# A change to a kernel

A Trainium2 kernel in raw Bass. Each change is traced through the code before it is run; then its result is given, and at the end why.

## The inputs

From the reference program:

~~~python
kernel_name = 'mk_macaron_d2_jaxref_r8_7416b0'
~~~

The reference program's inputs, by name, type and shape:

~~~text
L0_attn_x: float32 [4, 1024, 128]
L0_attn_Wq: float32 [128, 128]
L0_attn_bq: float32 [128]
L0_attn_Wk: float32 [128, 128]
L0_attn_bk: float32 [128]
L0_attn_Wv: float32 [128, 128]
L0_attn_bv: float32 [128]
L0_attn_Wo: float32 [128, 128]
L0_attn_bo: float32 [128]
L0_attn_projection: float32 [16, 32, 8]
L0_ffn_expert_sel: float32 [32, 128]
L0_ffn_keys: float32 [32, 128, 64]
L0_ffn_values: float32 [32, 64, 128]
L1_attn_P_q: float32 [16, 128, 64]
L1_attn_P_k: float32 [16, 128, 64]
L1_attn_P_v: float32 [16, 128, 64]
L1_attn_P_o: float32 [16, 128, 64]
L1_ffn_Wg: float32 [128, 8]
L1_ffn_W1: float32 [8, 128, 512]
L1_ffn_b1: float32 [8, 512]
L1_ffn_W2: float32 [8, 512, 128]
L1_ffn_b2: float32 [8, 128]
~~~

## The kernel

This version passes the check below. Parts that the changes do not touch are left out, as marked.

~~~python
from contextlib import ExitStack
from dataclasses import dataclass
from typing import Callable
import concourse.bass as bass
from concourse import mybir
F32 = mybir.dt.float32
F32R = mybir.dt.float32r
BF16 = mybir.dt.bfloat16
I32 = mybir.dt.int32
U32 = mybir.dt.uint32
ALU = mybir.AluOpType
ACT = mybir.ActivationFunctionType
AX = mybir.AxisListType
P = 128
BATCH, SEQ = 4, 1024
T = BATCH * SEQ
NT = T // P
BT = 4
BLK = BT * P
NB = T // BLK
LN_EPS = 1e-5
E0, F0, TOP0 = 32, 64, 4
# ... lines 23 to 28 left out
E1, F1 = 8, 512
# ... lines 30 to 41 left out
ROWS = E1 * REGION + BLK
# ... lines 43 to 53 left out
def build(nc, I, out):
# ... lines 55 to 66 left out
    xh = sb("xh", [P, T], F32R)
    xl = sb("xl", [P, T], F32R)
# ... lines 69 to 85 left out
    later = sb("later", [P, T], F32, later_mem)
    later_mem.close()
    spare_sets_room = sb("spare_sets_room", [P, T], F32R)
    gate = sb("gate", [P, NT, 32], F32)
    ident = sb("ident", [P, P], F32)
    before = sb("before", [P, P], BF16)
# ... lines 92 to 95 left out
    sel32 = sb("sel32", [P, E0], F32)
# ... lines 97 to 116 left out
    psum = top.enter_context(nc.psum_tensor("psum", [P, 8, BLK], F32))
    def bank(k):
        return psum[:, k, :]
    def tiles(k):
        return psum[:, k, :].rearrange("p (t d) -> p t d", t=BT)
    def blk(i, n=BLK):
        return bass.ds(i * n, n)
# ... lines 124 to 131 left out
    spare_v, spare_p = sb("spare_v", [P, 1], F32), sb("spare_p", [P, 1], F32)
    def apart(e, spare):
        return e.tensor_tensor(spare[:], spare[:], spare[:], ALU.mult)
    LN_STEPS = 15
    def ln_step(e, i, k, step, xn_ready, nt=BT):
# ... lines 137 to 187 left out
    def split_dve(dve, S):
        def low(i):
            dve.wait_ge(S["xh_done"], i + 1)
            dve.tensor_tensor(xl[:, blk(i)], bank(i % 2), xh[:, blk(i)].bitcast(F32), ALU.subtract
                              ).then_inc(S["xl_done"], 1)
# ... lines 193 to 203 left out
    def split_pe(pe, S, beside=None):
# ... lines 205 to 254 left out
    f_dnh, f_dnl, f_dn = wreg[:, 2, :], wreg[:, 3, :], w32[:, 2, :]
# ... lines 256 to 261 left out
    def setup():
# ... lines 263 to 270 left out
        S = {n: sem("op_" + n) for n in names}
# ... lines 272 to 275 left out
        gtok, left = choice_rooms()
# ... lines 277 to 280 left out
        with nc.Block() as block:
# ... lines 282 to 306 left out
            def _(pool):
# ... lines 308 to 352 left out
                def low(i):
                    pool.wait_ge(S["xT_out"], i + 1)
                    pool.wait_ge(S["xh_done"], i + 1)
                    pool.tensor_tensor(xl[:, blk(i)], xT[:, blk(i)], xh[:, blk(i)].bitcast(F32), ALU.subtract)
                def rest_of(k, part, parts):
                    hi, lo, w = weights[k]
                    pool.wait_ge(cast, k + 1)
                    step = w.shape[1] // parts
# ... lines 361 to 373 left out
            def _(pe):
# ... lines 375 to 380 left out
                def logits_of(i):
                    pe.wait_ge(S["xT_out"], i + 1)
                    wait_past(pe, S["gate_in"], i - 1)
                    for t in range(BT):
                        last = pe.matmul(bank(B_L[i % 2])[:, t * E0:(t + 1) * E0], xT[:, blk(i * BT + t, P)], sel32[:],
                                         start=True, stop=True)
                    last.then_inc(S["logit_done"], 1)
                def small_ones():
# ... lines 389 to 399 left out
                    pe.matmul(bank(B_M)[:, BLK // 2:BLK // 2 + E1], mean_of[:], rawG[:], start=True, stop=True).then_inc(tr_done, 1)
# ... lines 401 to 413 left out
                pe.transpose(bank(B_P)[:, 0:E0], rawS[:], ident[0:E0, 0:E0]).then_inc(s_turned, 1)
# ... lines 415 to 426 left out
            def _(act):
                def normalise(i):
                    act.wait_ge(S["set"], i // HALF + 1)
                    wait_past(act, S["xT_done"], i - 1)
                    for t in range(BT):
                        at = i * BT + t
                        last = act.activation(ed[:, i % 2, t, :], x[:, at, :], ACT.Identity, bias=kept_nb[:, at:at + 1],
                                              scale=kept_rs[:, at:at + 1])
                    last.then_inc(S["xn_ready"], 1)
                def copy_xT(i):
                    act.wait_ge(S["xT_done"], i + 1)
                    act.activation(xT[:, blk(i)], bank(B_X[i % 2]), ACT.Copy).then_inc(S["xT_out"], 1)
                    act.activation(xh[:, blk(i)], bank(B_X[i % 2]), ACT.Copy).then_inc(S["xh_done"], 1)
                def squash(i):
                    act.wait_ge(S["logit_done"], i + 1)
                    wait_past(act, S["gate_set"], i - 1)
                    act.activation(gtok[i % 2][:, :, 0:E0], bank(B_L[i % 2])[:, 0:P].rearrange("p (t e) -> p t e", t=BT), ACT.Sigmoid
                                   ).then_inc(S["gate_in"], 1)
                def round_weights(k, load, count):
                    hi, lo, w = weights[k]
                    act.wait_ge(load, 16 * count)
                    act.activation(hi, w, ACT.Copy).then_inc(cast, 1)
                def little_ones():
                    act.wait_ge(wp_done, 2)
                    act.activation(pbd, bank(B_P), ACT.Copy).then_inc(wp_out, 1)
                    act.activation(turned_w, bank(B_W)[:, 0:2 * P], ACT.Copy).then_inc(wp_out, 1)
                    act.activation(b_cols, bcol[:, 1:2].to_broadcast([P, P]), ACT.Copy).then_inc(wp_out, 1)
                    act.wait_ge(tr_done, 1)
                    act.activation(b1c[:], bank(B_M)[:, 0:NF1], ACT.Copy)
                    act.activation(b2c[:], bank(B_M)[:, NF1:NF1 + E1], ACT.Copy).then_inc(a_hi, 1)
                def fold(k):
                    act.wait_ge(folded, k + 1)
                    if k < 2:
                        src = bank((B_V, B_W)[k])
                        act.activation(raw_fold[:, k, :], src, ACT.Copy).then_inc(fold_raw, 1)
                        act.activation((wkp, wqp)[k][:, 0], src, ACT.Copy).then_inc(fold_out, 1)
# ... lines 463 to 472 left out
                act.activation(sel32[:], bank(B_P)[:, 0:E0], ACT.Copy).then_inc(s_set, 1)
# ... lines 474 to 491 left out
            def _(dve):
                n = 0
                def then(ins):
                    nonlocal n
                    n += 1
                    ins.then_inc(S["step"], 1)
                    dve.wait_ge(S["step"], n)
# ... lines 499 to 504 left out
                def choose(k):
                    dve.wait_ge(S["gate_in"], k + 1)
                    choose_gates(dve, k, S, gtok[k % 2], left[k % 2])
                dve.memset(spare_v[:], 0.0).then_inc(zeroed, 1)
                dve.wait_ge(zeroed, 1)
                for a in range(2):
                    last = dve.memset(gtok[a][:, :, E0:], FILL)
                last.then_inc(S["filled"], 1)
                dve.wait_ge(S["filled"], 1)
# ... lines 514 to 521 left out
                for k in range(NB):
                    choose(k)
                    if k == 6:
                        dve.wait_ge(tr_done, 1)
                        dve.wait_ge(a_hi, 1)
                        dve.tensor_tensor(wg_centred[:], rawG[:], bank(B_M)[:, BLK // 2:BLK // 2 + E1], ALU.subtract)
    top8 = sb("top8", [P, BT, 8], F32)
    GW = E0 + 8 - TOP0
    FILL = -1.0
    def product3(pe, dst, wh, wl, i, start=True, stop=True):
        pe.matmul(dst, wh, xl[:, blk(i)], start=start, stop=False)
        pe.matmul(dst, wl, xh[:, blk(i)], start=False, stop=False)
        return pe.matmul(dst, wh, xh[:, blk(i)], start=False, stop=stop)
    def wait_past(e, semaphore, count):
        if not isinstance(count, int) or count > 0:
            e.wait_ge(semaphore, count)
    def choice_rooms():
# ... lines 539 to 558 stand in the diff
    run, place = sb("run", [P, (E1 + 1) * 2 * BT], F32), sb("place", [P, E1, 2 * BT], F32)
    taken, shift = sb("taken", [P, E1], F32), sb("shift", [P, E1], F32)
# ... lines 561 to 565 left out
    N = NT * E1
    L, G = (own[:, k, :].rearrange("p (t e) -> p t e", t=NT) for k in range(2))
    before_all, upto, pos = later[:, 0:1], later[:, 1:1 + 2 * N], later[:, 0:2 * N]
# ... lines 569 to 571 left out
    ends = later[:, 0:(2 * E1 + 1) * NT].rearrange("p (e t) -> p e t", t=NT)[:, :, 0]
    A = later[:, 4 * N:5 * N].rearrange("p (t e) -> p t e", t=NT)
    tmp = later[:, 6 * N:8 * N].rearrange("p (c e t) -> p c e t", c=2, e=E1)
    adj, both, sums, s1, s2 = (later[:, 8 * N + a:8 * N + a + w] for a, w in ((0, 2 * E1), (16, 2 * E1), (32, 2 * NT), (96, NT),
# ... lines 576 to 580 left out
    def choose_step(dve, i, k, S, found):
        four = blk(i, BT)
        if k < COUNT_AT:
            step = S["pick_step"]
            wait_past(dve, step, COUNT_AT * i + k)
        else:
            step = S["place_step"]
            wait_past(dve, step, PLACES * i + k - COUNT_AT)
        if k == 0:
            dve.wait_ge(S["logit_done"], i + 1)
# ... lines 591 to 638 left out
        last.then_inc(step, 1)
# ... lines 640 to 644 left out
    def fill_row(act, i, t, S):
# ... lines 646 to 648 left out
        at = i * BT + t
        last = act.activation(row_of(i)[:, t, :, 0:P], x[:, at:at + 1, :].to_broadcast([P, 2, P]), ACT.Identity,
                              bias=kept_nb[:, at:at + 1], scale=kept_rs[:, at:at + 1])
        last.then_inc(S["filled"], 1)
# ... lines 653 to 656 left out
    def send_rows(pool, i, S):
# ... lines 658 to 660 left out
        pool.wait_ge(S["filled"], BT * (i + 1))
        pool.wait_ge(S["tagged"], i + 1)
        apart(pool, spare_p).then_inc(S["spaced"], 1)
# ... lines 664 to 671 left out
    def experts(dve, S):
        n = 0
        def then(ins):
            nonlocal n
            n += 1
            ins.then_inc(S["end_step"], 1)
            dve.wait_ge(S["end_step"], n)
# ... lines 679 to 696 left out
        dve.tensor_copy(expert_of[:], found[:, 0:SPARSE + 2]).then_inc(S["listed"], 1)
# ... lines 698 to 711 left out
        dve.tensor_tensor(pos, pos, bank(2), ALU.add).then_inc(S["sorted"], 1)
# ... lines 713 to 744 left out
    def heads_sems():
        return {n: sem("heads_" + n) for n in ("q_load", "k_load", "v_load", "o_load", "q_scaled", "q_hi", "k_hi", "v_hi",
                                               "o_dealt", "o_turned")}
# ... lines 748 to 766 left out
        act.activation(raw_q, raw_q, ACT.Copy, scale=-LOGIT_SCALE).then_inc(H["q_scaled"], 1)
# ... lines 768 to 786 left out
    MOE_AT = 10
    staged = w32[:, 3, :].rearrange("p (a w n) -> p a w n", a=2, w=2)
    def moe_sems():
        return {"load": [sem(f"moe_load{a}") for a in range(2)], "cast": sem("moe_cast"), "split": sem("moe_split")}
# ... lines 791 to 806 left out
    def gated(ph, nf, up, dn, func, scale):
        names = ["up_done", "g_done", "act_done", "hg_done", "hi_done", "lo_dve", "lo_pool", "dn_done", "oT_ready",
                 "back_done", "added", "xn_ready", "xT_done", "xh_done", "xl_done", "step", "blanked"]
        S = {n: sem(f"{ph}_{n}") for n in names}
        B_UP, B_G, B_OUT, B_BACK, B_XT = (0, 1), (2, 3), (4, 7), 5, 6
# ... lines 812 to 837 left out
        def tensor(pe):
            def up_product(i, j, at, odd):
# ... lines 840 to 842 left out
                product3(pe, bank(B_UP[j % 2]), col(up[0], j), col(up[1], j), i).then_inc(S["up_done"], 1)
# ... lines 844 to 866 left out
            def next_xT(i, first):
                pe.wait_ge(S["xn_ready"], i + 1)
                if not first:
                    pe.wait_ge(S["xl_done"], i)
                for t in range(BT):
                    last = pe.transpose(tiles(B_XT)[:, t, :], xn[:, t, :], ident[:])
                last.then_inc(S["xT_done"], 1)
# ... lines 874 to 886 left out
        def scalar(act):
# ... lines 888 to 893 left out
            def high(i, j, first):
# ... lines 895 to 898 left out
                act.activation(hh[:, j % SLOTS, :], hg[:, j % 2, :], ACT.Copy).then_inc(S["hi_done"], 1)
            def evacuate(i, odd, first):
# ... lines 901 to 903 left out
                act.activation(oT, bank(B_OUT[odd]), ACT.Copy, scale=scale).then_inc(S["oT_ready"], 1)
            def next_high(i):
                act.wait_ge(S["xT_done"], i + 1)
                act.activation(xh[:, blk(i)], bank(B_XT), ACT.Copy).then_inc(S["xh_done"], 1)
# ... lines 908 to 920 left out
        def vector(dve):
# ... lines 922 to 929 left out
            def low(i, j, at):
                n = i * nf + j
                dve.wait_ge(S["hi_done"], n + 1)
                if at >= 1 or j >= SLOTS:
                    dve.wait_ge(S["dn_done"], n - SLOTS + 1)
                dve.tensor_tensor(hl[:, j % SLOTS, :], hg[:, j % 2, :], hh[:, j % SLOTS, :].bitcast(F32),
                                  ALU.subtract).then_inc(S["lo_dve"], 1)
# ... lines 937 to 940 left out
            def normalise(i, k, first):
                if k == 0:
                    dve.wait_ge(S["added"], i + 1)
                if k == LN_STEPS - 1 and not first:
                    dve.wait_ge(S["xT_done"], i)
                ln_step(dve, i, k, S["step"], S["xn_ready"])
            def next_low(i):
                dve.wait_ge(S["xh_done"], i + 1)
                dve.tensor_tensor(xl[:, blk(i)], bank(B_XT), xh[:, blk(i)].bitcast(F32),
                                  ALU.subtract).then_inc(S["xl_done"], 1)
            def one_block(i, at, odd, live=True):
                for j in range(nf):
                    if live:
                        apply_gate(i, j, at, odd)
                        if j >= 1 and by_dve(j - 1):
                            low(i, j - 1, at)
                    for k, first in tail_blocks(i, at, j, AT_ADD):
                        add_residual(k, first)
                    for n in range(LN_STEPS):
                        for k, first in tail_blocks(i, at, j, AT_LN + n // RATE):
                            normalise(k, n, first)
                    for k, first in tail_blocks(i, at, j, AT_LOW):
                        next_low(k)
            all_blocks(dve, one_block)
        def gpsimd(pool):
            def low(i, j, first):
                n = i * nf + j
                pool.wait_ge(S["hi_done"], n + 1)
                if not first or j >= SLOTS:
                    pool.wait_ge(S["dn_done"], n - SLOTS + 1)
                pool.tensor_tensor(hl[:, j % SLOTS, :], hg[:, j % 2, :], hh[:, j % SLOTS, :].bitcast(F32),
                                   ALU.subtract).then_inc(S["lo_pool"], 1)
            def one_block(i, at, odd, live=True):
                for j in range(nf):
                    if live and not by_dve(j):
                        low(i, j, at == 0)
            all_blocks(pool, one_block)
# ... lines 978 to 991 stand in the diff
        EVAC, BACK, ADD, TURN, COPY, LOGIT, ROOT = 2, 2, 3, 4, 4, 5, 4
        NORM = [4] * 3 + [5] * 5
        LATE = nf < NF0
        if LATE:
            PICK, COUNT, PLACE, LAST_COUNT, LAST_PLACE = [7] * 6 + [8] * 5, 13, 14, 9, 10
            FILL, TAG = 7, 8
        else:
            PICK, COUNT, PLACE, LAST_COUNT, LAST_PLACE = [6] * 6 + [7] * 5, 8, 9, 8, 9
            FILL, TAG = 5, 5
# ... lines 1001 to 1009 left out
            return [divmod(n, nf)] if 0 <= n < NB * nf else []
# ... lines 1011 to 1018 stand in the diff
                wait_past(pe, S["hid_done"], n - len(B_UP) + 1)
                product3(pe, bank(B_UP[n % len(B_UP)]), col(up[0], j), col(up[1], j), i).then_inc(S["up_done"], 1)
            def down_product(i, j):
# ... lines 1022 to 1025 left out
                pe.matmul(bank(B_OUT[i % 2]), col(dn, j), hidden[:, n % HID, :], start=(j == 0), stop=(j == nf - 1)
                          ).then_inc(S["dn_done"], 1)
# ... lines 1028 to 1033 stand in the diff
            def turn_x(k):
                pe.wait_ge(S["added"], k + 1)
                for t in range(BT):
                    last = pe.transpose(tiles(B_TURN)[:, t, :], x[:, k * BT + t, :], ident[:])
                last.then_inc(S["xT_done"], 1)
            def logits_of(k):
                pe.wait_ge(S["xT_copied"], k + 1)
                if k >= 1 and not LATE:
                    pe.wait_ge(S["place_step"], PLACES * (k - 1) + 3)
                for t in range(BT):
                    at = RAW_AT + t * E1
                    last = pe.matmul(bank(B_R)[:, at:at + E1], xT[:, t * P:(t + 1) * P], wg_centred[:], start=True, stop=True)
                last.then_inc(S["logit_done"], 1)
            def count(k):
                pe.wait_ge(S["pick_step"], COUNT_AT * (k + 1))
                chosen = m16[:, :, blk(k, BT)].rearrange("p (c e) t -> p e c t", c=2)
                w = 2 * E1 * BT
# ... lines 1051 to 1064 stand in the diff
                    for k in blocks_at(i, j, LOGIT):
                        logits_of(k)
                    for k in blocks_at(i, j, TURN):
# ... lines 1068 to 1074 stand in the diff
            count_all(pe, S)
        def scalar(act):
            def copy_gates(i):
                act.wait_ge(S["g_done"], i + 1)
                wait_past(act, S["hid_done"], (i - 1) * nf)
                act.activation(hg[:, i % 2, :], bank(B_G), ACT.Copy).then_inc(S["g_copied"], 1)
            def evacuate(k):
                act.wait_ge(S["dn_done"], nf * (k + 1))
                wait_past(act, S["back_done"], k)
                act.activation(oT, bank(B_OUT[k % 2]), ACT.Copy, scale=scale).then_inc(S["oT_ready"], 1)
            def copy_xT(k):
# ... lines 1086 to 1096 stand in the diff
                        deviation(act, k, S)
                    for k in blocks_at(i, j, EVAC):
                        evacuate(k)
# ... lines 1100 to 1109 stand in the diff
            act.wait_ge(S["logits_scaled"], 1)
            act.activation(G, L, ACT.Exp).then_inc(S["exp_done"], 1)
        def vector(dve):
            def apply_gates(i, j):
# ... lines 1114 to 1119 left out
                if relu:
# ... lines 1121 to 1124 left out
            def add_residual(k):
                dve.wait_ge(S["back_done"], k + 1)
                xb = x[:, blk(k, BT), :]
                dve.tensor_tensor(xb, xb, tiles(B_TURN), ALU.add).then_inc(S["added"], 1)
# ... lines 1129 to 1134 stand in the diff
                        apply_gates(i, j)
                    for k in last_apart(i, j, PLACE, LAST_PLACE):
                        if LATE and k + 1 < NB:
# ... lines 1138 to 1143 stand in the diff
                    for k in blocks_at(i, j, TAG):
                        tag_rows(dve, k, S)
                    for k in blocks_at(i, j, ADD):
                        add_residual(k)
                    for n in range(NORMS):
                        for k in blocks_at(i, j, NORM[n]):
                            measure_step(dve, k, n, S)
# ... lines 1151 to 1166 stand in the diff
        return Stage(S, tensor, scalar, vector, gpsimd, sync)
    UNROLL = SEQ // BLK
    KVN = P + 1 + HPC
    NORMS = 8
    def measure_step(dve, k, n, S):
        v, y0, z = var[:], rs[:], rt[:]
        y = kept_rs[:, blk(k, BT)]
        if n == 0:
            dve.wait_ge(S["added"], k + 1)
        wait_past(dve, S["step"], NORMS * k + n)
        if n == 3:
            dve.wait_ge(S["root"], k + 1)
        if n == 0:
            apart(dve, spare_v)
            for t in range(BT):
                last = dve.bn_stats(st[:, t, :], x[:, k * BT + t, :])
        elif n == 1:
            apart(dve, spare_v)
# ... lines 1185 to 1200 left out
        last.then_inc(S["step"], 1)
    def deviation(act, k, S):
        act.wait_ge(S["step"], NORMS * k + 2)
# ... lines 1204 to 1210 left out
    def linear_kv():
        names = ("kv_done", "f_done", "biased", "squared", "reduced", "rooted", "n_set", "inv", "spread", "scaled", "f_ready", "cleared",
                 "sums_done", "fin_step", "y_ready", "turned", "kept", "summed", "ks_read", "w_load")
        S = {n: sem(f"a0_{n}") for n in names}
        B_F, B_KV, B_X, B_T = (0, 1, 2), (3, 4), (5, 6), 7
        KVT, FEATS = w0[:, :, 1:3, :].rearrange("p a k n -> p a (k n)"), wkp
        def there(i):
            return 0 <= i < NB
# ... lines 1219 to 1222 left out
        STEPS = NB + UNROLL + 2
# ... lines 1224 to 1227 left out
        with nc.Block() as block:
# ... lines 1229 to 1287 left out
            def _(sp):
# ... lines 1289 to 1292 left out
                sp.wait_ge(S["w_load"], 16 * (P // E0))
            @block.gpsimd
            def _(pool):
                for a in range(2):
                    last = pool.memset(feat_k[a][:, :, :, P:P + 1], 1.0)
                last.then_inc(S["cleared"], 1)
# ... lines 1299 to 1306 left out
            def _(act):
                for i in range(NB):
# ... lines 1309 to 1316 left out
                    act.activation(k_inv[i % 2].rearrange("p t c (h d) -> p (t c h) d", d=HD0),
                                   rn[:].unsqueeze(2).to_broadcast([P, BT * H0, HD0]), ACT.Copy).then_inc(S["spread"], 1)
            @block.vector
            def _(dve):
# ... lines 1321 to 1374 left out
                dve.wait_ge(S["cleared"], 1)
                for i in range(STEPS):
# ... lines 1377 to 1387 left out
                        finish(b)
                    for b in batch_at(i, KEEP):
# ... lines 1390 to 1408 stand in the diff
            @block.tensor
            def _(pe):
# ... lines 1411 to 1421 left out
                def attend(i, k):
# ... lines 1423 to 1425 left out
                    else:
                        wait_past(pe, S["den_step"], 2 * i - 1)
# ... lines 1428 to 1443 left out
                def project(i):
                    pe.wait_ge(S["o_ready"], i + 1)
                    wait_past(pe, S["added"], i)
                    for t in range(BT):
                        last = pe.matmul(tiles(B_Y)[:, t, :], o_cols[:, t * P:(t + 1) * P], wo0[:], start=True, stop=True)
# ... lines 1449 to 1465 stand in the diff
                        features(i, 0)
                    if there(i - 2):
                        turn_wide(i - 2)
                    if there(i):
                        features(i, 1)
                        norms(i)
# ... lines 1472 to 1479 stand in the diff
                    if there(i):
# ... lines 1481 to 1486 left out
            def _(act):
# ... lines 1488 to 1501 left out
                def widen(i):
                    act.wait_ge(S["inv"], i + 1)
                    wait_past(act, S["w_turned"], i)
                    act.activation(r_wide.rearrange("p (g d) -> p g d", d=HD0), rn[:].unsqueeze(2).to_broadcast([P, BT * H0, HD0]),
                                   ACT.Copy).then_inc(S["wide"], 1)
                def normalise(i):
                    act.wait_ge(S["scaled"], i + 1)
                    wait_past(act, S["xT_done"], i)
                    for t in range(BT):
# ... lines 1511 to 1530 stand in the diff
                    if there(i):
                        square(i)
# ... lines 1533 to 1567 stand in the diff
                    dve.wait_ge(S["n_set"], i + 1)
                    dve.wait_ge(S["num_done"], i + 1)
# ... lines 1570 to 1572 left out
                def denominator(i):
                    dve.wait_ge(S["den_done"], i + 1)
                    wait_past(dve, S["d_turned"], i)
                    dve.scalar_tensor_tensor(q_den[:], q_norm[:, i % 2, :], kv_flat[:, i // UNROLL, 1:2], bank(B_DEN), ALU.mult, ALU.add
                                             ).then_inc(S["den_step"], 1)
                    dve.wait_ge(S["den_step"], 2 * i + 1)
                    dve.scalar_tensor_tensor(q_den[:], q_norm[:, i % 2, :], DEN_MIN, q_den[:], ALU.mult, ALU.max).then_inc(S["den_set"], 1)
                    apart(dve, spare_v).then_inc(S["den_step"], 1)
# ... lines 1581 to 1588 left out
                    dve.tensor_tensor(o_cols, q_num[:], bank(B_T), ALU.mult).then_inc(S["o_ready"], 1)
                def add_residual(i):
# ... lines 1591 to 1603 stand in the diff
                    if there(i - 3):
                        add_residual(i - 3)
                        for k in range(2):
                            measure_step(dve, i - 3, k, S)
                    if there(i - 2):
# ... lines 1609 to 1623 stand in the diff
                 "b1_set", "b2_set", "oT_ready", "back_done", "y_out", "spaced", "weight_step", "weighted")
        S = {n: sem(f"{ph}_{n}") for n in names}
        x_load, to_load, y_sent = ([sem(f"{ph}_{n}{a}") for a in range(2)] for n in ("x_load", "to_load", "y_sent"))
        w_now = xh[:].rearrange("p (a k n) -> p a k n", a=2, k=4)
        xb = xl[:, 0:4 * BLK].rearrange("p (a k n) -> p a k n", a=2, k=2)
        x_in = row[:].rearrange("p s c w -> p (s c w)")[:, 0:2 * BLK].rearrange("p (a t d) -> p a t d", a=2, t=BT)
        y_row = ed
        gates = gate[:].rearrange("p t e -> p (t e)")
        hid = [r[:, 0, :], r[:, 1, :], gates[:, 0:BLK], gates[:, BLK:]]
        yT = hg[:, 0, :]
        B_UP, B_OUT, B_BACK, B_XT = (0, 1, 2, 3), (4, 7), 5, 6
# ... lines 1635 to 1639 left out
            def there(self):
                return self.loop or 0 <= self.c < SPARSE
# ... lines 1642 to 1653 left out
        def sync(sp):
            def rows_from(sp, b):
                first = sp.value_load(row_at[0:1, bass.ds(b.n + 1, 1)], min_val=0, max_val=ROWS - BLK)
# ... lines 1657 to 1668 left out
            sp.wait_ge(before["listed"], 1)
# ... lines 1670 to 1672 left out
        def tensor(pe):
            def turn(b):
                pe.wait_ge(x_load[b.odd], 16 * (b.half + 1))
                if b.past(1):
                    pe.wait_ge(S["xl_done"], b.n)
# ... lines 1678 to 1680 left out
            def up(b, j):
# ... lines 1682 to 1684 left out
                if j == 0:
                    pe.wait_ge(S["xl_done"], b.n + 1)
                    pe.wait_ge(S["w_up"], b.n + 1)
                dst, cols = bank(B_UP[j]), slice(j * P, (j + 1) * P)
                high, low = (w_now[:, b.odd, k, cols] for k in (0, 1))
# ... lines 1690 to 1692 left out
            def down(b, j):
# ... lines 1694 to 1699 left out
                high, low = (w_now[:, b.odd, k, cols] for k in (2, 3))
# ... lines 1701 to 1720 left out
            pe.wait_ge(before["sorted"], 1)
            iterations(pe, one)
        def scalar(act):
# ... lines 1724 to 1732 left out
            def high(b, j):
# ... lines 1734 to 1737 left out
                act.activation(hh[:, j, :], hid[j], ACT.Copy).then_inc(S["hi_done"], 1)
# ... lines 1739 to 1745 left out
            def next_high(b):
                act.wait_ge(S["xt_done"], b.n + 1)
                if b.past(2):
                    act.wait_ge(S["up_done"], (b.n - 1) * Q)
                act.activation(xb[:, b.odd, 0], bank(B_XT), ACT.Copy).then_inc(S["xh_done"], 1)
# ... lines 1751 to 1764 left out
        def vector(dve):
            def low(b, j):
                n = b.n * Q + j
                dve.wait_ge(S["hi_done"], n + 1)
                if b.past(1):
                    dve.wait_ge(S["dn_done"], n - Q + 1)
                dve.tensor_tensor(hl[:, j, :], hid[j], hh[:, j, :].bitcast(F32), ALU.subtract
                                  ).then_inc(S["lo_done"], 1)
# ... lines 1773 to 1792 left out
            def next_low(b):
                dve.wait_ge(S["xh_done"], b.n + 1)
                dve.tensor_tensor(xb[:, b.odd, 1], bank(B_XT), xb[:, b.odd, 0].bitcast(F32), ALU.subtract
                                  ).then_inc(S["xl_done"], 1)
# ... lines 1797 to 1846 left out
        S = {n: sem(f"{ph}_{n}") for n in names}
# ... lines 1848 to 1925 left out
    def softmax_diagonal():
        names = ("projected", "out_act", "out_dve", "k_hi", "k_lo", "q_hi", "q_lo", "multiplied", "scored", "mx_done", "diag_in",
                 "exp_done", "own_turned", "arg_set", "all_exp", "inverted", "p_set", "blanked")
        S = {n: sem(f"a1_{n}") for n in names}
# ... lines 1930 to 1990 left out
        with nc.Block() as block:
# ... lines 1992 to 2014 left out
            def _(pe):
# ... lines 2016 to 2084 left out
                pe.wait_ge(S["exp_done"], UNITS * NS)
                turn_own(PER - 1, bank(0)).then_inc(S["own_turned"], 1)
            @block.scalar
            def _(act):
                def copy_out(v):
                    for k, (kind, half) in enumerate(PROJECT):
                        if half == 0:
                            wait_copy(act, v, k, kind)
                            act.activation(copy_of(v, kind, half), bank(project_bank(v, k)), ACT.Copy).then_inc(S["out_act"], 1)
# ... lines 2094 to 2097 left out
                for u in range(UNITS):
                    if u < UNITS - 1:
                        copy_out(u + 1)
                    for n, q in enumerate(ORDER):
                        for a in range(2):
# ... lines 2103 to 2108 left out
                            last.then_inc(S["exp_done"], 1)
# ... lines 2110 to 2112 left out
            def _(dve):
# ... lines 2114 to 2131 left out
                def arguments(b, src):
                    all_t = arg[:, b * QT:(b + 1) * QT, :].rearrange("p (c k) e -> p c k e", k=2)
                    dve.wait_ge(S["exp_done"], (b + 1) * PAIRS * NS)
                    dve.tensor_tensor(all_t, all_t, turned_own(src), ALU.subtract).then_inc(S["arg_set"], 1)
# ... lines 2136 to 2152 left out
                dve.wait_ge(S["exp_done"], UNITS * NS)
# ... lines 2154 to 2163 left out
    ffn = dict(nf=NF0, up=(f_uph, f_upl), scale=0.5)
# ... lines 2165 to 2173 left out
    def gated_and_moe(ph, moe, final, **kind):
        sort = sorted_ffn(ph, **kind)
        experts_of = moe_experts(moe + "e", sort.S)
        combine = moe_combine(moe + "c", experts_of.S, final)
        with nc.Block() as block:
            @block.sync
            def _(sp):
                sort.sync(sp)
                experts_of.sync(sp)
                combine.sync(sp)
            @block.tensor
            def _(pe):
                sort.tensor(pe)
                experts_of.tensor(pe)
                combine.tensor(pe)
            @block.scalar
            def _(act):
                sort.scalar(act)
                experts_of.scalar(act)
                combine.scalar(act)
            @block.vector
            def _(dve):
                sort.vector(dve)
                experts_of.vector(dve)
                combine.vector(dve)
            @block.gpsimd
            def _(pool):
                sort.gpsimd(pool)
                experts_of.gpsimd(pool)
                combine.gpsimd(pool)
    setup()
    end_phase()
    gated_alone("f0", dn=(f_dnh, f_dnl), func=ACT.Relu, **ffn)
    end_phase()
    linear_kv()
# ... lines 2209 to 2215 stand in the diff
    gated_and_moe("a1o", "m1", True, dn=o_dn, relu=False, **heads)
    top.close()
# ... lines 2218 to 2237 left out
~~~

## The check

Each version is built for the chip and then run in the instruction-level simulator with its race detector on. The run must end, and the outputs must be finite and agree with the reference within bounds. A version can fail by a data race, a semaphore race, a deadlock, NaN or inf, wrong values, a read of memory that it has not written, or a refusal by the build. The simulator fills memory that was never written with NaN and refuses most reads of bytes that still belong to an earlier tile. The race detector takes semaphore waits and drains, with what follows from them, as order. Queue order serves between TensorE's matmuls and transposes, except in the row-tile case below; on another engine it does not order a compute instruction's write after an earlier compute instruction's read, whatever the distance. It also counts as data races, when nothing orders them, two engines on one PSUM bank and 32-partition quadrant, reads included; two matmuls from different row tiles of one tiling mode into one bank and quadrant; and two Pool instructions in which different Q7 cores both read or both write the same 16 partitions, the cores being counted from each operand's start partition. A wait on an engine's compute instruction covers its earlier compute instructions. Most reads of SBUF or PSUM bytes last written under another tensor's name are refused, padding included.

## Change 1, to the kernel above

~~~diff
--- before.py
+++ after.py
@@ -539,20 +539,23 @@
         gtok = [r[:, a, 0:BT * GW].rearrange("p (t e) -> p t e", t=BT) for a in range(2)]
         left = [hg[:, a, 0:BT * GW].rearrange("p (t e) -> p t e", t=BT) for a in range(2)]
         return gtok, left
-    def choose_gates(dve, k, S, gtok, left):
-        apart(dve, spare_v)
-        for t in range(BT):
-            last = dve.max(top8[:, t, :], gtok[:, t, 0:E0])
-        last.then_inc(S["max_done"], 1)
-        dve.wait_ge(S["max_done"], k + 1)
-        dve.memset(top8[:, :, TOP0:], FILL).then_inc(S["top_set"], 1)
-        dve.wait_ge(S["top_set"], k + 1)
-        apart(dve, spare_v)
-        for t in range(BT):
-            last = dve.match_replace(left[:, t, :], top8[:, t, :], gtok[:, t, :], 0.0)
-        last.then_inc(S["rest_set"], 1)
-        dve.wait_ge(S["rest_set"], k + 1)
-        dve.tensor_tensor(gate[:, blk(k, BT), :], gtok[:, :, 0:E0], left[:, :, 0:E0], ALU.subtract).then_inc(S["gate_set"], 1)
+    def choose_gates(dve, k, S, gtok, left, parts=(0, 1, 2)):
+        if 0 in parts:
+            apart(dve, spare_v)
+            for t in range(BT):
+                last = dve.max(top8[:, t, :], gtok[:, t, 0:E0])
+            last.then_inc(S["max_done"], 1)
+        if 1 in parts:
+            dve.wait_ge(S["max_done"], k + 1)
+            dve.memset(top8[:, :, TOP0:], FILL).then_inc(S["top_set"], 1)
+            dve.wait_ge(S["top_set"], k + 1)
+            apart(dve, spare_v)
+            for t in range(BT):
+                last = dve.match_replace(left[:, t, :], top8[:, t, :], gtok[:, t, :], 0.0)
+            last.then_inc(S["rest_set"], 1)
+        if 2 in parts:
+            dve.wait_ge(S["rest_set"], k + 1)
+            dve.tensor_tensor(gate[:, blk(k, BT), :], gtok[:, :, 0:E0], left[:, :, 0:E0], ALU.subtract).then_inc(S["gate_set"], 1)
     m16 = sb("m16", [P, 2 * E1, NT], BF16)
     eq, rest = (sb(n, [P, BT, E1], F32) for n in ("eq", "rest"))
     most, top_at = sb("most", [P, BT], F32), sb("top_at", [P, BT], F32)
@@ -978,14 +981,17 @@
         def sync(sp):
             blank_rows(sp, S["blanked"])
         return Stage(S, tensor, scalar, vector, gpsimd, sync)
-    def sorted_ffn(ph, nf, up, dn, relu, scale, load_heads=False):
+    def sorted_ffn(ph, nf, up, dn, relu, scale, first=False):
         names = ("up_done", "g_done", "g_copied", "hid_done", "dn_done", "oT_ready", "back_done", "added", "step", "root", "scaled",
                  "xT_done", "xT_copied", "logit_done", "r_init", "pick_step", "place_step", "counted", "filled", "tagged", "spaced", "all_counted",
-                 "end_step", "logits_scaled", "pos_step", "listed", "sorted", "exp_done")
+                 "end_step", "logits_scaled", "pos_step", "listed", "sorted", "exp_done", "routed", "gate_in", "cleared", "max_done",
+                 "top_set", "rest_set", "gate_set")
         S = {n: sem(f"{ph}_{n}") for n in names}
         S["sent"] = [sem(f"{ph}_sent{a}") for a in range(2)]
-        H = heads_sems() if load_heads else None
-        M = moe_sems() if load_heads else None
+        H, M = (heads_sems(), moe_sems()) if first else (None, None)
+        ROUTE, SQUASH, CHOICE = 9, 10, (11, 12, 13)
+        GATES_AT = nf - 2 if first else nf - 3
+        gtok, left = (r[:, a, 0:BT * GW].rearrange("p (t e) -> p t e", t=BT) for a in range(2))
         B_UP, B_G, B_OUT, B_TURN, B_R = (0, 1, 2), 3, (4, 7), 5, 6
         BEHIND = 2
         xT = ed[:, 0].rearrange("p t d -> p (t d)")
@@ -1011,8 +1017,15 @@
         def col(w, j):
             return w[:, j * P:(j + 1) * P]
         def tensor(pe):
+            def route(i):
+                wait_past(pe, S["xT_copied"], i - 1)
+                for t in range(BT):
+                    last = pe.matmul(bank(B_TURN)[:, t * E0:(t + 1) * E0], later[:, blk(i * BT + t, P)], sel32[:], start=True, stop=True)
+                last.then_inc(S["routed"], 1)
             def gates_of(i):
                 wait_past(pe, S["g_copied"], i)
+                if first:
+                    pe.wait_ge(S["gate_set"], i + 1)
                 spread_gates(pe, bank(B_G), i).then_inc(S["g_done"], 1)
             def up_product(i, j):
                 n = i * nf + j
@@ -1028,6 +1041,8 @@
             def back(k):
                 pe.wait_ge(S["oT_ready"], k + 1)
                 wait_past(pe, S["xT_copied"], k)
+                if first:
+                    pe.wait_ge(S["gate_in"], min(k + 2, NB))
                 for t in range(BT):
                     last = pe.transpose(tiles(B_TURN)[:, t, :], oT[:, t * P:(t + 1) * P], ident[:])
                 last.then_inc(S["back_done"], 1)
@@ -1051,14 +1066,19 @@
                 for a, m in enumerate((before, onesb)):
                     last = pe.matmul(bank(B_R)[:, a * w:(a + 1) * w], m[:], chosen, start=True, stop=True)
                 last.then_inc(S["counted"], 1)
-            gates_of(0)
+            if first:
+                route(0)
             for i in range(PERIODS):
                 for j in range(nf):
                     if i < NB:
                         up_product(i, j)
+                    if i == 0 and j == 2:
+                        gates_of(0)
                     for k, m in behind(i, j):
                         down_product(k, m)
-                    if j == nf - 3 and i < NB - 1:
+                    if first and j == ROUTE and i < NB - 1:
+                        route(i + 1)
+                    if j == GATES_AT and i < NB - 1:
                         gates_of(i + 1)
                     for k in last_apart(i, j, COUNT, LAST_COUNT):
                         count(k)
@@ -1068,7 +1088,7 @@
                         turn_x(k)
                     for k in blocks_at(i, j, BACK):
                         back(k)
-            if load_heads:
+            if first:
                 heads_pe(pe, H)
             pe.wait_ge(S["hid_done"], NB * nf)
             pe.wait_ge(S["g_copied"], NB)
@@ -1086,11 +1106,20 @@
                 act.wait_ge(S["xT_done"], k + 1)
                 wait_past(act, S["logit_done"], k)
                 act.activation(xT, bank(B_TURN), ACT.Copy).then_inc(S["xT_copied"], 1)
+            def squash(i):
+                act.wait_ge(S["routed"], i + 1)
+                wait_past(act, S["gate_set"], i)
+                act.activation(gtok[:, :, 0:E0], bank(B_TURN)[:, 0:P].rearrange("p (t e) -> p t e", t=BT), ACT.Sigmoid
+                               ).then_inc(S["gate_in"], 1)
+            if first:
+                squash(0)
             copy_gates(0)
             for i in range(PERIODS):
                 for j in range(nf):
-                    if load_heads and j == MOE_AT and i < E1:
+                    if first and j == MOE_AT and i < E1:
                         moe_high(act, M, i)
+                    if first and j == SQUASH and i < NB - 1:
+                        squash(i + 1)
                     for k in blocks_at(i, j, COPY):
                         copy_xT(k)
                     for k in blocks_at(i, j, ROOT):
@@ -1100,10 +1129,11 @@
                     for t in range(BT):
                         for k in blocks_at(i, j, FILL + t):
                             fill_row(act, k, t, S)
-                    if j == nf - 2 and i < NB - 1:
+                    if j == GATES_AT + 1 and i < NB - 1:
                         copy_gates(i + 1)
-            if load_heads:
+            if first:
                 act.wait_ge(M["split"], E1)
+                act.wait_ge(S["gate_set"], NB)
                 heads_high(act, H)
                 heads_deal(act, H)
                 heads_turned(act, H)
@@ -1129,6 +1159,15 @@
             dve.tensor_scalar(taken[:], iota[:, 0:E1], float(REGION), None, ALU.mult).then_inc(S["r_init"], 1)
             dve.memset(run[:, 0:1], 0.0).then_inc(S["r_init"], 1)
             dve.wait_ge(S["r_init"], 2)
+            def choose(i, parts=(0, 1, 2)):
+                if 0 in parts:
+                    dve.wait_ge(S["gate_in"], i + 1)
+                    wait_past(dve, S["step"], NORMS * (i - 1))
+                choose_gates(dve, i, S, gtok, left, parts)
+            if first:
+                dve.memset(gtok[:, :, E0:], FILL).then_inc(S["cleared"], 1)
+                dve.wait_ge(S["cleared"], 1)
+                choose(0)
             for i in range(PERIODS):
                 for j in range(nf):
                     if i < NB:
@@ -1138,6 +1177,9 @@
                             dve.wait_ge(S["logit_done"], k + 2)
                         for n in range(COUNT_AT, CHOOSE):
                             choose_step(dve, k, n, S, bank(B_R))
+                    for part, at in enumerate(CHOICE):
+                        if first and j == at and i < NB - 1:
+                            choose(i + 1, (part,))
                     for n in range(COUNT_AT):
                         for k in blocks_at(i, j, PICK[n]):
                             choose_step(dve, k, n, S, bank(B_R))
@@ -1151,16 +1193,16 @@
             experts(dve, S)
             dve.wait_ge(S["step"], NORMS * NB)
             dve.tensor_tensor(L, L, kept_rs[:].unsqueeze(2).to_broadcast([P, NT, E1]), ALU.mult).then_inc(S["logits_scaled"], 1)
-            if load_heads:
+            if first:
                 heads_low(dve, H)
             positions(dve, S)
         def gpsimd(pool):
             for k in range(NB):
-                if load_heads:
+                if first:
                     moe_low(pool, M, k)
                 send_rows(pool, k, S)
         def sync(sp):
-            if load_heads:
+            if first:
                 moe_load(sp, M)
                 sp.wait_ge(S["dn_done"], NB * nf)
                 heads_load(sp, H, S)
@@ -1390,19 +1432,15 @@
                         keep(b)
                     for b in batch_at(i, SPREAD):
                         spread(b)
-    q_xT = later[:, 0:2 * BLK].rearrange("p (a n) -> p a n", a=2)
-    q_gtok = later[:, 2 * BLK:2 * BLK + 4 * BT * GW].rearrange("p (k t e) -> p k t e", k=4, t=BT)
-    q_left = [later[:, 4 * BLK + a * BT * GW:4 * BLK + (a + 1) * BT * GW].rearrange("p (t e) -> p t e", t=BT) for a in range(2)]
     feat_q = [raw_flat[:, a * NCH * BLK:(a + 1) * NCH * BLK].rearrange("p (c n) -> p c n", c=NCH) for a in range(2)]
     q_sq, r_wide, o_cols, q_raw = r[:, 0, :], r[:, 1, :], hg[:, 0, :], hg[:, 1, :]
     def linear_q():
         names = ("q_done", "squared", "nn_done", "rooted", "n_set", "s_done", "relu_done", "num_done", "den_done", "num_set", "den_step",
                  "den_set", "d_turned", "inv", "wide", "w_turned", "o_ready", "y_done", "added", "step", "root", "scaled", "xn_ready",
-                 "xT_done", "xT_out", "xh_done", "low_done", "logit_done", "logit_out", "gate_in", "filled", "max_done", "top_set", "rest_set",
-                 "gate_set")
+                 "xT_done", "xT_out", "xh_done", "xl_done")
         S = {n: sem(f"a0q_{n}") for n in names}
         B_Q, B_S, B_NUM, B_DEN, B_T, B_XT, B_Y = 0, (1, 2), 3, 4, 5, 6, 7
-        STEPS = NB + 5
+        STEPS = NB + 4
         def there(i):
             return 0 <= i < NB
         with nc.Block() as block:
@@ -1449,17 +1487,11 @@
                     last.then_inc(S["y_done"], 1)
                 def next_xT(i):
                     pe.wait_ge(S["xn_ready"], BT * (i + 1))
-                    wait_past(pe, S["logit_out"], i)
+                    wait_past(pe, S["xl_done"], i)
+                    wait_past(pe, S["xT_out"], i)
                     for t in range(BT):
                         last = pe.transpose(tiles(B_XT)[:, t, :], xn[:, t, :], ident[:])
                     last.then_inc(S["xT_done"], 1)
-                def logits_of(i):
-                    pe.wait_ge(S["xT_out"], i + 1)
-                    pe.wait_ge(S["xh_done"], i + 1)
-                    for t in range(BT):
-                        last = pe.matmul(bank(B_XT)[:, t * E0:(t + 1) * E0], q_xT[:, i % 2, t * P:(t + 1) * P], sel32[:],
-                                         start=True, stop=True)
-                    last.then_inc(S["logit_done"], 1)
                 for i in range(STEPS):
                     if there(i):
                         query(i)
@@ -1472,8 +1504,6 @@
                         features(i, 2)
                     if there(i - 2):
                         project(i - 2)
-                    if there(i - 4):
-                        logits_of(i - 4)
                     if there(i - 1):
                         attend(i - 1, 0)
                         attend(i - 1, 1)
@@ -1511,20 +1541,10 @@
                         at = i * BT + t
                         act.activation(xn[:, t, :], x[:, at, :], ACT.Identity, bias=kept_nb[:, at:at + 1],
                                        scale=kept_rs[:, at:at + 1]).then_inc(S["xn_ready"], 1)
-                def copy_xT(i):
+                def next_high(i):
                     act.wait_ge(S["xT_done"], i + 1)
-                    wait_past(act, S["low_done"], i - 1)
-                    act.activation(q_xT[:, i % 2], bank(B_XT), ACT.Copy).then_inc(S["xT_out"], 1)
                     act.activation(xh[:, blk(i)], bank(B_XT), ACT.Copy).then_inc(S["xh_done"], 1)
-                def logits_out(i):
-                    act.wait_ge(S["logit_done"], i + 1)
-                    wait_past(act, S["gate_set"], i - 3)
-                    act.activation(q_gtok[:, i % 4, :, 0:E0], bank(B_XT)[:, 0:P].rearrange("p (t e) -> p t e", t=BT), ACT.Copy
-                                   ).then_inc(S["logit_out"], 1)
-                def squash(i):
-                    both = q_gtok[:, i % 4 - 1:i % 4 + 1].rearrange("p k t e -> p (k t) e")[:, :, 0:E0]
-                    act.wait_ge(S["logit_out"], i + 1)
-                    act.activation(both, both, ACT.Sigmoid).then_inc(S["gate_in"], 2)
+                    act.activation(later[:, blk(i)], bank(B_XT), ACT.Copy).then_inc(S["xT_out"], 1)
                 for i in range(STEPS):
                     if there(i - 2):
                         widen(i - 2)
@@ -1533,35 +1553,21 @@
                         features(i, 0)
                         features(i, 1)
                     if there(i - 4):
-                        copy_xT(i - 4)
+                        next_high(i - 4)
                     if there(i):
                         root(i)
                         features(i, 2)
-                    if there(i - 4):
-                        logits_out(i - 4)
                     if there(i - 3):
                         deviation(act, i - 3, S)
                         normalise(i - 3)
                     if there(i):
                         features(i, 3)
-                    if there(i - 4) and i % 2:
-                        squash(i - 4)
             @block.gpsimd
             def _(pool):
-                def norm(i):
+                for i in range(NB):
                     pool.wait_ge(S["rooted"], i + 1)
                     wait_past(pool, S["den_set"], i - 1)
                     pool.tensor_scalar(q_norm[:, i % 2, :], q_raw, NORM_EPS, None, ALU.add).then_inc(S["n_set"], 1)
-                def low(i):
-                    pool.wait_ge(S["xT_out"], i + 1)
-                    pool.wait_ge(S["xh_done"], i + 1)
-                    pool.tensor_tensor(xl[:, blk(i)], q_xT[:, i % 2], xh[:, blk(i)].bitcast(F32), ALU.subtract
-                                       ).then_inc(S["low_done"], 1)
-                for i in range(STEPS):
-                    if there(i):
-                        norm(i)
-                    if there(i - 4):
-                        low(i - 4)
             @block.vector
             def _(dve):
                 def numerator(i):
@@ -1591,13 +1597,9 @@
                     dve.wait_ge(S["y_done"], i + 1)
                     xb = x[:, blk(i, BT), :]
                     dve.tensor_tensor(xb, xb, tiles(B_Y), ALU.add).then_inc(S["added"], 1)
-                def choose(k):
-                    dve.wait_ge(S["gate_in"], k // 2 * 2 + 2)
-                    dve.wait_ge(S["den_step"], 2 * min(k + 6, NB))
-                    dve.wait_ge(S["step"], NORMS * min(k + 4, NB))
-                    choose_gates(dve, k, S, q_gtok[:, k % 4], q_left[k % 2])
-                last = dve.memset(q_gtok[:, :, :, E0:].rearrange("p k t e -> p (k t) e"), FILL).then_inc(S["filled"], 1)
-                dve.wait_ge(S["filled"], 1)
+                def next_low(i):
+                    dve.wait_ge(S["xh_done"], i + 1)
+                    dve.tensor_tensor(xl[:, blk(i)], bank(B_XT), xh[:, blk(i)].bitcast(F32), ALU.subtract).then_inc(S["xl_done"], 1)
                 for i in range(STEPS):
                     if there(i - 2):
                         inverse(i - 2)
@@ -1609,15 +1611,14 @@
                         quotient(i - 2)
                     if there(i - 3):
                         measure_step(dve, i - 3, 2, S)
+                    if there(i - 4):
+                        next_low(i - 4)
                     if there(i - 3):
                         for k in range(3, NORMS):
                             measure_step(dve, i - 3, k, S)
                     if there(i - 1):
                         numerator(i - 1)
                         denominator(i - 1)
-                    if there(i - 6):
-                        choose(i - 6)
-                choose(NB - 1)
     def moe_experts(ph, before):
         Q = F1 // P
         names = ("up_done", "act_done", "hi_done", "lo_done", "dn_done", "xt_done", "xh_done", "xl_done", "w_up", "w_dn",
@@ -2209,7 +2210,7 @@
     end_phase()
     linear_q()
     end_phase()
-    gated_and_moe("f1", "m0", False, dn=f_dn, relu=True, load_heads=True, **ffn)
+    gated_and_moe("f1", "m0", False, dn=f_dn, relu=True, first=True, **ffn)
     end_phase()
     softmax_diagonal()
     end_phase()
~~~

### Trace

1. The diff in order.
   - `choose_gates` gains `parts`; its body is split in three (top8, gtok, left, gate; max_done, top_set, rest_set, gate_set).
   - `sorted_ffn` takes `first`, seven more semaphores, ROUTE/SQUASH/CHOICE/GATES_AT, and gtok/left in `r`.
   - PE gains `route` into B_TURN (bank 5) from `later` and `sel32`. `gates_of(0)` moves to j == 2, and `gates_of` and `back` gain waits.
   - ACT gains `squash`, a later `copy_gates`, and a `gate_set` wait before `heads_high`.
   - DVE gains the FILL memset and `choose` in parts. Pool and SP change only in name.
   - `linear_q` loses logits, squash and choose, and STEPS becomes NB + 4. `next_xT` gets waits on xl_done and xT_out. ACT `next_high` reads B_XT (bank 6) twice, into xh and `later`. Pool loses `low`; DVE gains `next_low`, which reads bank 6.
   - The f1 call passes `first=True`.

2. `choose_gates` by parts. With the default (0, 1, 2) the order is unchanged. Split, part 1 starts with `max_done` at k+1 and part 2 with `rest_set` at k+1. Block 0 is whole, and blocks 1 to 7 each run parts 0, 1, 2 at j = 11, 12, 13 of one period, so the counts climb 1 to 8. top8 is rewritten by the next block's part 0 after the previous `rest_set` wait. This closes.

3. Bank 5, first trips. `route(0)` writes it and `squash(0)` waits routed 1 and reads. `gates_of(0)` waits gate_set 1, which DVE reaches after gate_in 1. So `route(1)` at period 0, j = 9, follows the read, though `wait_past(xT_copied, 0)` emits nothing. `back(0)` waits gate_in `min(2, 8)` = 2, past `squash(1)`. `route(2)` waits xT_copied 1, past `turn_x(0)`, whose own wait is added 1. A middle trip: `back(3)` waits gate_in 5 and `route(5)` waits xT_copied 4. Last: `back(7)` waits 8, and all eight squashes exist. The precise placing by `blocks_at` is left out; with one block per period this closes.

4. Can the moved `gates_of(0)` hang? At j = 2 products 0, 1 and 2 use the three B_UP banks, and product 2 needs `hid_done` at 0, so it does not wait. `down_product(0, 0)` is behind by 2 and follows `gates_of(0)` in the code. DVE `choose(0)` precedes its loop and ACT `squash(0)` precedes `copy_gates(0)`. The chain route, squash, choose, gates, copy has no cycle. For i+1 with nf = 16, the PE reaches j = 14 after products through 14; DVE parts end at j = 13, needing only products up to 13. No cycle.

5. Who wrote gtok before its reads? Columns E0 onward come from the memset with the `cleared` wait, columns 0:E0 from `squash` under gate_in. `squash(i)` waits gate_set i before overwriting. The single `left` is read by part 2 (gate_set i) and next written by part 1 of the following block; DVE waits gate_in i+1, whose `squash` waited gate_set i, so that closes too. Whether `apply_gates` or the hidden rooms use `r` is left out.

6. `later` in `route`: all 8 blocks are written as F32 under that name by `next_high` in `linear_q`, with a phase end between. The printed DVE writer of `later` lies in `positions`, after the loop. Whether `moe_high` touches the overlaid room is left out.

7. `linear_q`, PE side of bank 6. `next_xT(i)` waits xl_done i and xT_out i. At i = 1 both are 1: DVE's read and both ACT reads of block 0 are over. The PE overwrite is ordered.

8. Bank 6 between the two readers. ACT:
   `act.activation(xh[:, blk(i)], bank(B_XT), ACT.Copy).then_inc(S["xh_done"], 1)`
   `act.activation(later[:, blk(i)], bank(B_XT), ACT.Copy).then_inc(S["xT_out"], 1)`.
   DVE: `dve.wait_ge(S["xh_done"], i + 1)` and then `tensor_tensor(xl..., bank(B_XT), ...)`. For block 0, xh_done reaches 1 when the first ACT copy completes. The second ACT copy then runs over all 512 columns and 128 partitions of bank 6, and DVE starts its own read of the same bank and quadrants. Does any wait order them? DVE never waits xT_out in this phase. The Trainium skill's page on PSUM says ScalarE and VectorE reads on one bank and quadrant collide, and the check counts reads too.

9. Could another DVE wait cover it indirectly? At step 4 DVE, before `next_low(0)`, does `inverse(2)`, `add_residual(1)`, measure steps 0 to 2 of block 1, and `quotient(2)`. y_done for block 1 comes from `project(1)`, a PE step earlier. The wide and turned path comes from ACT `widen(2)`, issued ahead of `next_high(0)` in the same step. The root wait of `measure_step` stands at n == 3, after `next_low`. ACT work issued after `next_high` at step 4 (`root(4)`, `features(4, 2)`, `deviation(1)`) feeds nothing these waits name. Some bodies of `inverse` and `quotient` are left out, but their inputs concern block 2.

10. Could the order be the other way, ACT's second copy after DVE's read? ACT waits only xT_done before both copies, not xl_done. Neither direction is ordered. By contrast `split_dve` waits xh_done in a phase where setup's `copy_xT` issues xT_out first and xh_done second, so there the last read carries the count waited for. Here the order is reversed.

11. Remaining places. Pool's loop now only norms, and `q_raw` keeps its waits. The removed `choose` waits on den_step and step go with their block. In `sorted_ffn`, `spare_v` stays on DVE. No new operand breaks a memory rule: the F32 matmul takes `later` and `sel32` from SBUF.

12. Weighing. The route and choice machinery closes in its printed lines, with left-out rooms as lesser doubts. The unordered ACT and DVE reads of bank 6 recur for every block, start almost together after xh_done, and come in a phase before f1. The forecast is a PSUM bank conflict reported as a data race.

Verdict before the run: it fails with a data race (chance of passing: 6 in 100).

### Result

The version failed with a data race.

~~~text
PsumBankConflict: PSUM bank conflict (core 0): DVE READ(psum) and the earlier Activation READ(psum) both use PSUM bank 6, partitions 0-31, and nothing orders them: the earlier instruction is Activation instruction #412 and engine DVE is only synchronized with Activation instructions through #411.
Prior Instruction I-5505 : ACT Activation out=[dt.float32@later_set:[[4096, 128], [1, 512]]] in=[dt.float32@psum_set+3072:[[4096, 128], [1, 512]], 0, 1, 0] func=ActivationFunctionType.Copy  update:S[a0q_xT_out]++1
Current Instruction I-5780 : DVE TensorTensor wait:S[a0q_xh_done]>=1 out=[dt.float32r@xl_set:[[4096, 128], [1, 512]]] in=[dt.float32@psum_set+3072:[[4096, 128], [1, 512]], dt.float32@xh_set:[[4096, 128], [1, 512]]] op=AluOpType.subtract  update:S[a0q_xl_done]++1
~~~

## Trying a fix

Steps 8 to 10 found this: ACT #412 (I-5505) is `next_high`'s second bank 6 read, updating `xT_out`, while DVE I-5780 waits only `xh_done` 1, hence synchronization through #411. A repair must put both ACT reads under DVE's wait; making the `xh` copy last does so.

~~~diff
--- before.py
+++ after.py
@@ -1544,6 +1544,6 @@
                 def next_high(i):
                     act.wait_ge(S["xT_done"], i + 1)
+                    act.activation(later[:, blk(i)], bank(B_XT), ACT.Copy).then_inc(S["xT_out"], 1)
                     act.activation(xh[:, blk(i)], bank(B_XT), ACT.Copy).then_inc(S["xh_done"], 1)
-                    act.activation(later[:, blk(i)], bank(B_XT), ACT.Copy).then_inc(S["xT_out"], 1)
                 for i in range(STEPS):
                     if there(i - 2):
~~~

With `xh_done` on the later ACT read, DVE's existing wait covers both reads; PE still waits `xl_done` and `xT_out`, so no count changes and no cycle arises. Doubts remain in f1: left-out uses of `r`, `spare_v` after place steps, and the local `FILL` of 5 hiding -1.0 in the `gtok` padding. The last looks harmless, since `max` and the gate difference use only the first `E0` columns. Chance of passing: 77 in 100.

The patched version passed the check.

The run confirms that DVE's `xh_done` wait now covers both ACT reads of bank 6; the patched version was not run on a chip. The patch cures the fault, and the only overlap it removes, DVE's read beside the copy into `later`, was the fault itself. The try's "must" is too strong: DVE could instead wait for `xT_out` and subtract from the copy in `later`, which would leave ACT the bank's only reader. One place is left to mend: in `sorted_ffn` the `gtok` memset takes the local `FILL`, 5 in f1, while `choose_gates` uses -1.0. The check passed with it.

## Why change 1 failed

The deciding rule is in the stated check, which counts two engines' reads of one PSUM bank and quadrant as a race when nothing orders them, and on the Trainium skill's PSUM page. A wait on an engine's compute instruction covers its earlier compute instructions, not its later ones. Before the change Pool's `low` took its operand from `q_xT` in SBUF, and ACT was the bank's only reader. A chip would be exposed: that page measured ScalarE reads against VectorE reads raising `PSUM_COLLISION`, mostly with wrong data.

The trace in hindsight. The forecast was right. Step 8 decided it and step 9 ruled out an indirect cover. Step 10 misplaces its contrast: "`split_dve` waits xh_done in a phase where setup's `copy_xT` issues xT_out first". The printed `low` in `setup` is Pool's and reads `xT` in SBUF, while the call of `split_dve` is left out. Step 4's "nf = 16" rests on an unprinted `NF0`. Step 5 asks who wrote the `gtok` padding but not with which value, and so passes over the local `FILL`. Steps 3, 5 and 6 lean on left-out placings and rooms. The patched version keeps that routing code, so those doubts are settled for the simulator's check.

To carry over. When a change makes a second engine read a PSUM bank, check each of the first engine's reads of the same bank and quadrants: a wait must order it before or after the second engine's read. A wait on the last of those reads covers the earlier ones, and taking the data from an SBUF copy avoids the second reader.
